# A change to a kernel

A Trainium2 kernel in raw Bass. Each change is traced through the code before it is run; then its result is given, and at the end why.

## The inputs

From the reference program:

~~~python
kernel_name = 'mk_flamingo_gated_d2_seqx_r4_8d3de0'
~~~

The reference program's inputs, by name, type and shape:

~~~text
x: float32 [16, 256, 256]
ctx_1024: float32 [16, 256, 256]
g_xattn: float32 [2]
g_ffn: float32 [2]
L0_xattn_Wq: float32 [256, 256]
L0_xattn_Wk: float32 [256, 256]
L0_xattn_Wv: float32 [256, 256]
L0_ffn_gate_w: float32 [32, 256]
L0_ffn_e_bias: float32 [32]
L0_ffn_up_w: float32 [32, 128, 256]
L0_ffn_down_w: float32 [32, 256, 128]
L0_ffn_shared_up_w: float32 [512, 256]
L0_ffn_shared_down_w: float32 [256, 512]
L1_xattn_wq: float32 [256, 256]
L1_xattn_bq: float32 [256]
L1_xattn_wk: float32 [256, 256]
L1_xattn_bk: float32 [256]
L1_xattn_wv: float32 [256, 256]
L1_xattn_bv: float32 [256]
L1_xattn_wo: float32 [256, 256]
L1_xattn_bo: float32 [256]
L1_ffn_W_fc: float32 [1024, 256]
L1_ffn_W_proj: float32 [256, 1024]
~~~

## The kernel

This version passes the check below. Parts that the changes do not touch are left out, as marked.

~~~python
from contextlib import ExitStack
import numpy as np
import concourse.bass as bass
from concourse import mybir
F32 = mybir.dt.float32
F16 = mybir.dt.float16
I32 = mybir.dt.int32
ALU = mybir.AluOpType
ACT = mybir.ActivationFunctionType
AX_X = mybir.AxisListType.X
P = 128
NB, SEQ, D = 16, 256, 256
DT = D // P
PAIR = 2
T = PAIR * SEQ
TT = T // P
# ... lines 17 to 23 left out
HEADS, HD = 16, 16
# ... lines 25 to 70 left out
class Banks:
    def __init__(self, banks, full, read, steps):
        self.banks, self.full, self.read, self.steps = banks, full, read, list(steps)
    def bank(self, step):
        return self.banks[self.steps.index(step) % len(self.banks)]
    def reader(self, step):
        return self.read[self.steps.index(step) % len(self.banks)]
    def full_at(self, g, step):
        return g * len(self.steps) + self.steps.index(step) + 1
    def read_at(self, g, step, done=1):
        k, n = self.steps.index(step), len(self.banks)
        return HEAD + g * len(range(k % n, len(self.steps), n)) + k // n + done
# ... lines 83 to 107 left out
def by_slot(steps):
    assert len({at for at, _ in steps}) == len(steps)
    return [step for _, step in sorted(steps)]
# ... lines 111 to 158 left out
def build(nc, x, ctx, gates, weights0, weights_r, weights1, consts, ebias, bqk, bv, x_mid, ct_mid, xs, ys, den_mid, out):
    with ExitStack() as whole:
# ... lines 161 to 195 left out
        before = sb("before", [P, GROUPS + 1, EXPERTS], F16, layer0)
# ... lines 197 to 268 left out
        def in_turn(turn, length, steps):
            for at, work, *args in sorted(steps, key=lambda s: s[0]):
# ... lines 271 to 277 left out
        with ExitStack() as first:
# ... lines 279 to 327 left out
            ringf = Banks(psum[2:4], sem("a_front_full"), [sem(f"a_front_read{b}") for b in range(2)],
                          ["k0", "k1", "x0", "x1", "v0", "v1", "q0", "q1"])
# ... lines 330 to 339 left out
            x_high = Signal(sem("a_x_high"), ["x0", "x1"])
# ... lines 341 to 527 left out
            def steps_act(act, g):
                def high_ctx():
                    act.wait_ge(ctx_in, 16 * (g + 1))
                    if g > 0:
                        ringf.wait_full(act, g - 1, "v1")
                        act.wait_ge(ct_out, 16 * g)
                    nc.scalar.activation(ct_hi, ctx_t[:, :, :], ACT.Copy, scale=SX).then_inc(ctx_high.sem, 1)
                def high_x(dt):
                    ringf.wait_full(act, g, f"x{dt}")
                    if g > 0:
                        ringf.wait_full(act, g - 1, "q1")
# ... lines 539 to 547 left out
                def normalise(k):
# ... lines 549 to 551 left out
                    elif g > 0:
                        ringf.wait_full(act, g - 1, "x1")
# ... lines 554 to 1003 left out
                    V.tensor_copy(xt[n % NX][:, 1, :, :].rearrange("p c t -> p (c t)"), turn_bank[1][:, :].bitcast(F16)) \
                     .then_inc(rows_turned[1], 1)
                turned_rows(0)
                for n in range(PAIRS + LAG):
                    if n + 1 < PAIRS:
                        turned_rows(n + 1)
                    if n < PAIRS:
                        dve.wait_ge(relu_done, n + 1)
                        wait(dve, hid_hi_done, n - 1)
                        wait(dve, hid_lo_done, n - 1)
                        V.tensor_tensor(hid[:, n % 2, :], relu[:, n % 2, :], relu[:, n % 2, :], ALU.mult).then_inc(hid_done, 1)
                    if 1 <= n <= PAIRS:
                        m = n - 1
                        dve.wait_ge(hid_hi_done, m + 1)
                        V.tensor_tensor(hid_lo[:, m % NH, :], hid[:, m % 2, :], hid_hi[:, m % NH, :], ALU.subtract) \
                         .then_inc(hid_lo_done, 1)
                    if n >= LAG:
                        tile = 2 * (n - LAG) + 1
                        dve.wait_ge(down_full, tile + 1)
                        wait(dve, stored[tile % NO], 16 * (tile // NO))
                        dve.wait_ge(shared_out, tile // 2 + 1)
                        for h in range(2):
                            ins = V.tensor_scalar(y[:, tile % NO, h, :], y_bank[tile % NY][:, h * D:(h + 1) * D],
                                                  row_share[:, tile // 2 % NS, 1, h:h + 1], None, ALU.mult)
                        ins.then_inc(y_done[1], 1)
                    if 30 <= n < 36:
                        y_rows(n - 30)
                    if n % 8 == 2 and n // 8 < PIECES1:
                        i = n // 8
                        dve.wait_ge(rounded1, i + 1)
                        V.scalar_tensor_tensor(out=w1_lo[:, i * n1:(i + 1) * n1], in0=stage1[i % 2][:, :], scalar=SW,
                                               in1=w1_hi[:, i * n1:(i + 1) * n1], op0=ALU.mult, op1=ALU.subtract) \
                         .then_inc(split1, 1)
            @block.gpsimd
            def _(pool):
                sets = [[pool.alloc_register(f"expert{n}_{i}") for i in range(BATCH_TILES)] for n in range(2)]
                pool.wait_ge(tab_in, 1)
                expert_of = []
                for n in range(PAIRS):
                    if 2 * n % BATCH_TILES == 0:
                        expert_of += entries(pool, 2, 2 * n // BATCH_TILES, sets, EXPERTS - 1)
                    pool.wait_ge(rows_loaded[n % NR], 32 * (n // NR + 1))
                    for j in range(2):
                        wait(pool, y_done[j], n - NS + 1)
                    for j in range(2):
                        ins = nc.gpsimd.tensor_copy(row_share[:, n % NS, j, :].unsqueeze(2),
                                                    rows[n % NR][:, j, :, bass.ds(expert_of[2 * n + j] + D, 1)])
                    ins.then_inc(shared_out, 1)
        layer0.close()
        with ExitStack() as second:
            NXT, NST, NPR, BATCH = 5, 3, 8, 4
            NQ = NB
            x_tok = [sb(f"x1_tok{r}", [P, TT, D], to=second) for r in range(NXT)]
            xn = sb("xn1", [P, TT, D], to=second)
            xn_f = sb("xn1_f", [P, PAIR, D], to=second)
            stats = sb("stats1", [P, TT, 6], to=second)
            moments, moments_f = (sb(f"moments1{n}", [P, TT, 2], to=second) for n in ("", "_f"))
            var_eps, rstd, shift = (sb(f"{n}1", [P, TT], to=second) for n in ("var_eps", "rstd", "shift"))
            var_eps_f, rstd_f, shift_f = (sb(f"{n}1_f", [P, PAIR], to=second) for n in ("var_eps", "rstd", "shift"))
            xt_hi, xt_lo = (sb(f"xt1_{n}", [P, DT, T], F16, second) for n in ("hi", "lo"))
            ct = [sb(f"ct1{p}", [P, 2, DT, T], F16, second) for p in range(2)]
            qk = sb("qk", [P, 2, T], to=second)
            qk_hi, qk_lo = ([sb(f"qk_{n}{p}", [P, 4, T], F16, second) for p in range(2)] for n in ("hi", "lo"))
            v_one = [sb(f"v_one{p}", [P, TT, HEADS, 2 * HD], to=second) for p in range(2)]
            ROLES = 3 * HD
            q_stack, k_stack = ([sb(f"{n}_stack{r}", [P, HEADS // 2, SEQ], F16, second) for r in range(NST)] for n in "qk")
            row_max = [sb(f"row_max{b}", [P, 2, 2, HEADS // 2], to=second) for b in range(PAIR)]
            max_hi, max_lo = (sb(f"max_{n}", [HEADS, SEQ], F16, second) for n in ("hi", "lo"))
            prob = sb("prob", [P, NPR, 2, SEQ], to=second)
            mixed = [sb(f"mixed{b}", [P, 2, 2 * SEQ], to=second) for b in range(PAIR)]
            den = sb("den_rows", [P, 4 * 4 * SEQ // P], to=second)
            den_inv = sb("den_inv", [P, 4 * 4 * SEQ // P], to=second)
            inverse = sb("inverse", [P, 2, 2 * SEQ], to=second)
            att_hi, att_lo = (sb(f"att_{n}", [P, 4, SEQ], F16, second) for n in ("hi", "lo"))
            xf_hi, xf_lo = (sb(f"xf1_{n}", [P, DT, SEQ], F16, second) for n in ("hi", "lo"))
            hid = sb("hid1", [P, 2, 2 * SEQ], to=second)
            hid_hi, hid_lo = (sb(f"hid1_{n}", [P, 2, 2 * SEQ], F16, second) for n in ("hi", "lo"))
            spikes = sb("spikes", [P, 2 * D], to=second)
            LEAST_DRIVE = spike_thresholds()
            heads, pairs = range(HEADS), range(HEADS // 2)
            UPS = FC // 2
# ... lines 1085 to 1091 stand in the diff
            EXP_AT = TURN_AT + 7
            MIXED = EXP_AT + ROW + 2
            DIVIDE = MIXED + 9
            WO_AT = DIVIDE + 5
            F_AT, UP_AT = WO_AT + 7, WO_AT + 9
            DOWN_LAG = 4
            COUNT_AT = UP_AT + 2 * (UPS - 1) + DOWN_LAG + 1
            FIRED_AT = COUNT_AT + 3
            LAST = FIRED_AT + ROW + 1
            BACK = LAST // TURN
            acc, ubank = psum[0], psum[1]
            firsts = Ring(psum[2:4], sem("c_first_full"), [sem(f"c_first_read{b}") for b in range(2)],
                          [(n, h) for n in range(NQ) for h in heads])
            seconds = Ring(psum[4:6], sem("c_second_full"), [sem(f"c_second_read{b}") for b in range(2)],
                           [(n, h) for n in range(NQ) for h in heads])
            front = Ring(psum[6:7], sem("c_front_full"), [sem("c_front_read")],
                         by_slot([(TURN * g + at, (g, s)) for g in range(GROUPS) for s, at in FRONT.items()]
                                 + [(ROW * n + TURN_AT, (n, "turn")) for n in range(NQ)]))
            tail = Ring(psum[7:8], sem("c_tail_full"), [sem("c_tail_read")],
                        by_slot([(ROW * n + at, (n, s)) for n in range(NQ)
                                 for s, at in [("wo", WO_AT), ("f", F_AT)]
                                 + [(f"up{i}", UP_AT + 2 * i) for i in range(UPS)]]))
            ctx_in = [sem(f"c_ctx_in{p}") for p in range(2)]
            x_in, x_out = ([sem(f"c_x_{n}{r}") for r in range(NXT)] for n in ("in", "out"))
            y_added = [sem(f"c_y_added{tt}") for tt in range(TT)]
            var_done, rsqrt, shifted, normed = (Events(sem(f"c_{n}")) for n in ("var", "rsqrt", "shifted", "normed"))
            var_f, rsqrt_f, shifted_f, normed_f = (Events(sem(f"c_{n}_f")) for n in ("var", "rsqrt", "shifted", "normed"))
            x_high = Events(sem("c_x_high"), DT)
            qk_high, qk_low = (Events(sem(f"c_qk_{n}"), 4) for n in ("high", "low"))
            values = Events(sem("c_values"), TT)
            stacked = [sem(f"c_stacked{r}") for r in range(NST)]
            STACKED = 12 * 16
            max_high, max_done = Events(sem("c_max_high")), Events(sem("c_max_done"))
            max_stacked = sem("c_max_stacked")
            mixing, mix_read = Events(sem("c_mixing"), HEADS // BATCH), Events(sem("c_mix_read"), 2)
            den_in, den_saved, inverse_in = sem("c_den_in"), sem("c_den_saved"), sem("c_inverse_in")
            inverted, att_done, att_high, att_low = (Events(sem(f"c_{n}")) for n in ("inverted", "att", "att_high", "att_low"))
            x_mixed, f_high = Events(sem("c_x_mixed")), Events(sem("c_f_high"))
            hid_done, hid_high, hid_low, down_done = (Events(sem(f"c_{n}"), UPS)
                                                      for n in ("hid", "hid_high", "hid_low", "down"))
            counted, fired = Events(sem("c_counted")), Events(sem("c_fired"))
            preset = sem("c_preset")
            block = second.enter_context(nc.Block())
            def turns(eng, steps_of):
                for t in range(GROUPS + BACK):
                    run(iter(range(TURN)), *[in_turn(back, TURN, steps_of(eng, t - back))
                                             for back in range(BACK, -1, -1) if 0 <= t - back < GROUPS])
            def sequences(g):
                return [(PAIR * g + b, ROW * b) for b in range(PAIR)]
            def x_of(n):
                return x_tok[n // PAIR % NXT][:, 2 * (n % PAIR):2 * (n % PAIR) + 2, :]
            def steps_sp(sp, g):
                def load_ctx(g):
                    if g >= 2:
                        front.wait_full(sp, (g - 2, "v1"))
                    sp.dma_start(ct[g % 2][:, :, :, :].rearrange("p n d t -> p (n d t)"), ct_mid[g]).then_inc(ctx_in[g % 2], 16)
                def load_x(g):
                    wait(sp, x_out[g % NXT], 16 * PAIR * (g // NXT))
                    sp.dma_start(x_tok[g % NXT][:, :, :], x_mid[g]).then_inc(x_in[g % NXT], 16)
                def stack(n, to, first, roles):
                    sp.wait_ge(qk_low.sem, qk_low.at(g, first + 1))
                    if n >= NST:
                        seconds.wait_full(sp, (n - NST, HEADS - 1))
                    else:
                        sp.wait_ge(preset, 1)
                    cols = slice(n % PAIR * SEQ, (n % PAIR + 1) * SEQ)
                    for m in range(2):
                        for r, part in enumerate(roles):
                            sp.dma_start(to[n % NST][64 * m + r * HD:64 * m + (r + 1) * HD, :, :],
                                         part[g % 2][:, first + m, cols]).then_inc(stacked[n % NST], 16)
                def stack_max(n):
                    sp.wait_ge(max_done.sem, max_done.at(n))
                    for m in range(2):
                        for r, part in enumerate((max_hi, max_lo)):
                            at = 64 * m + ROLES + r
                            sp.dma_start(q_stack[n % NST][at:at + 1, :, :], part[8 * m:8 * m + 8, :]).then_inc(max_stacked, 16)
                def load_den(n):
                    sp.wait_ge(mix_read.sem, mix_read.at(n, 1))
                    sp.dma_start(den[:, :], mixed[n % PAIR][HD:HD + 97:32, :, :]).then_inc(den_in, 16)
                def save_den(n):
                    sp.wait_ge(inverted.sem, inverted.at(n))
                    sp.dma_start(den_mid[n % PAIR].rearrange("c (r k) -> (c r) k", k=den.shape[1]), den_inv[:, :]) \
                      .then_inc(den_saved, 16)
                def spread_den(n):
                    sp.wait_ge(den_saved, 16 * (n + 1))
                    for c in range(4):
                        sp.dma_start(inverse[32 * c:32 * c + 32, :, :].rearrange("p n q -> p (n q)"),
                                     den_mid[n % PAIR, c].partition_broadcast(32)).then_inc(inverse_in, 16)
                def store_x(n):
                    sp.wait_ge(fired.sem, fired.at(n))
                    b = n % PAIR
                    sp.dma_start(out[g][:, 2 * b:2 * b + 2, :], x_of(n)).then_inc(x_out[g % NXT], 16)
                steps = []
                if g + 1 < GROUPS:
                    steps += [(8, load_x, g + 1), (10, load_ctx, g + 1)]
                for n, late in sequences(g):
                    steps += [(FRONT["q1"] - 2 + late, stack, n, k_stack, 0, (qk_hi, qk_hi, qk_lo)),
                              (FRONT["q1"] + 1 + late, stack, n, q_stack, 2, (qk_hi, qk_lo, qk_hi)),
                              (TURN_AT + 3 + late, stack_max, n), (MIXED + .5 + late, load_den, n),
                              (MIXED + 3 + late, save_den, n), (MIXED + 5 + late, spread_den, n),
                              (FIRED_AT + 1 + late, store_x, n)]
                return steps
            @block.sync
            def _(sp):
                sp.dma_start(ct[0][:, :, :, :].rearrange("p n d t -> p (n d t)"), ct_mid[0]).then_inc(ctx_in[0], 16)
                sp.dma_start(x_tok[0][:, :, :], x_mid[0]).then_inc(x_in[0], 16)
                turns(sp, steps_sp)
                for r in range(NXT):
                    sp.wait_ge(x_out[r], 16 * PAIR * len(range(r, GROUPS, NXT)))
            def steps_pe(pe, g):
                p = g % 2
                ct_hi, ct_lo = (ct[p][:, n, :, :] for n in range(2))
                def project(s, m, a_hi, a_lo):
                    front.wait_free(pe, (g, f"{s}{m}"))
                    if s == "k":
                        pe.wait_ge(ctx_in[p], 16 * (g // 2 + 1))
                    else:
                        front.wait_read(pe, (g, "x1"))
                    product(pe, front.bank((g, f"{s}{m}"))[:, :],
                            [(weight(w_hi, f"w{s}1", dt * D + m * P, P), weight(w_lo, f"w{s}1", dt * D + m * P, P),
                              a_hi[:, dt, :], a_lo[:, dt, :]) for dt in range(DT)]).then_inc(front.full, 1)
                def turn_x(dt):
                    pe.wait_ge(normed.sem, normed.at(g))
                    front.wait_free(pe, (g, f"x{dt}"))
                    transposes(pe, front.bank((g, f"x{dt}")), xn, dt).then_inc(front.full, 1)
                def values_of(n):
                    front.wait_free(pe, (g, f"v{n}"))
                    for half in range(2):
                        tt = 2 * n + half
                        mm = product(pe, front.bank((g, f"v{n}"))[:, half * D:(half + 1) * D],
                                     [(ct_hi[:, dt, tt * P:(tt + 1) * P], ct_lo[:, dt, tt * P:(tt + 1) * P],
                                       weight(w_hi, "wv1", dt * D, D), weight(w_lo, "wv1", dt * D, D))
                                      for dt in range(DT)])
                    mm.then_inc(front.full, 1)
                def maxima(n, j):
                    if j == 0:
                        pe.wait_ge(stacked[n % NST], STACKED * (n // NST + 1))
                    for m in range(2):
                        firsts.wait_free(pe, (n, 2 * j + m))
                    for qt in range(2):
                        for m in range(2):
                            rows = slice(64 * m, 64 * m + ROLES)
                            mm = pe.matmul(firsts.bank((n, 2 * j + m))[:, qt * SEQ:(qt + 1) * SEQ],
                                           q_stack[n % NST][rows, j, qt * P:(qt + 1) * P], k_stack[n % NST][rows, j, :],
                                           start=True, stop=True, tile_position=(64 * m, 0))
                            if qt == 1:
                                mm.then_inc(firsts.full, 1)
                def turn_max(n):
                    for h in (HEADS - 2, HEADS - 1):
                        firsts.wait_read(pe, (n, h))
                    front.wait_free(pe, (n, "turn"))
                    for qt in range(2):
                        mm = pe.transpose(front.bank((n, "turn"))[0:HEADS, qt * P:(qt + 1) * P],
                                          row_max[n % PAIR][:, qt, :, :].rearrange("p m j -> p (m j)"), ident)
                    mm.then_inc(front.full, 1)
                def scores(n, j):
                    if j == 0:
                        pe.wait_ge(max_stacked, 64 * (n + 1))
                    for m in range(2):
                        seconds.wait_free(pe, (n, 2 * j + m))
                    for kt in range(2):
                        for m in range(2):
                            rows = slice(64 * m, 64 * m + ROLES + 2)
                            mm = pe.matmul(seconds.bank((n, 2 * j + m))[:, kt * SEQ:(kt + 1) * SEQ],
                                           k_stack[n % NST][rows, j, kt * P:(kt + 1) * P], q_stack[n % NST][rows, j, :],
                                           start=True, stop=True, tile_position=(64 * m, 0))
                            if kt == 1:
                                mm.then_inc(seconds.full, 1)
                def mix(n, i):
                    b, half = n % PAIR, i % 2
                    if (n, i) == (0, 0):
                        pe.wait_ge(preset, 2)
                    if i == 0:
                        pe.wait_ge(values.sem, values.at(g, 2 * b + 1))
                    if half == 0:
                        wait(pe, mix_read.sem, mix_read.at(n, i // 2) - 1)
                    for h in range(BATCH * i + BATCH - 2, BATCH * (i + 1)):
                        seconds.wait_read(pe, (n, h))
                    for kt in range(2):
                        for c in range(BATCH):
                            mm = pe.matmul(ubank[32 * c:32 * c + 32, half * SEQ:(half + 1) * SEQ],
# ... lines 1273 to 1314 left out
                steps = ([(FRONT[f"k{m}"], project, "k", m, ct_hi, ct_lo) for m in range(2)]
                         + [(FRONT[f"x{dt}"], turn_x, dt) for dt in range(DT)]
                         + [(FRONT[f"q{m}"], project, "q", m, xt_hi, xt_lo) for m in range(2)]
                         + [(FRONT[f"v{n}"], values_of, n) for n in range(2)])
                for n, late in sequences(g):
                    steps += ([(EXP_AT + 2 * j + late, scores, n, j) for j in pairs]
                              + [(EXP_AT + BATCH * i + 5 + late, mix, n, i) for i in range(HEADS // BATCH)]
                              + [(MAX_AT + 2 * j + late, maxima, n, j) for j in pairs]
                              + [(TURN_AT + late, turn_max, n), (WO_AT + late, project_out, n), (F_AT + late, turn_f, n)]
                              + [(UP_AT + 2 * i + late, up, n, i) for i in range(UPS)]
                              + [(UP_AT + 2 * i + DOWN_LAG + late, down, n, i) for i in range(UPS)])
                return steps
# ... lines 1327 to 1329 left out
            def steps_act(act, g):
                p = g % 2
                def biased(s, m, first, bias):
# ... lines 1333 to 1342 left out
                    nc.scalar.activation(qk_hi[p][:, first + m, :], qk[:, m, :], ACT.Copy).then_inc(qk_high.sem, 1)
                def normalise():
                    act.wait_ge(shifted.sem, shifted.at(g))
                    if g > 0:
                        front.wait_full(act, (g - 1, "x1"))
# ... lines 1348 to 1402 left out
                steps = ([(FRONT[f"k{m}"] + 1, biased, "k", m, 0, 2) for m in range(2)]
                         + [(NORM_X + 5, normalise)]
                         + [(FRONT[f"x{dt}"] + .5, high_x, dt) for dt in range(DT)]
                         + [(FRONT[f"q{m}"] + .5, biased, "q", m, 2, 0) for m in range(2)])
                for n, late in sequences(g):
                    steps += ([(TURN_AT + 1 + late, high_max, n)]
                              + [(EXP_AT + 2 * j + 1 + late, exponents, n, j) for j in pairs]
                              + [(EXP_AT + 8 * (half + 1) + 2 + late, evacuate, n, half) for half in range(2)]
                              + [(DIVIDE + 1 + late, high_att, n), (WO_AT + 5 + late, normalise_f, n), (F_AT + 1 + late, high_f, n)]
                              + [(UP_AT + 2 * i + 1 + late, step, n, i) for i in range(UPS) for step in (rectify, square, high)])
                return steps
# ... lines 1414 to 1417 left out
            def steps_dve(dve, g):
# ... lines 1419 to 1442 left out
                def low_qk(m, first):
                    dve.wait_ge(qk_high.sem, qk_high.at(g, first + m))
                    V.tensor_tensor(qk_lo[p][:, first + m, :], qk[:, m, :], qk_hi[p][:, first + m, :], ALU.subtract) \
# ... lines 1446 to 1479 left out
                    V.tensor_tensor(mixed[n % PAIR][:, :, :], mixed[n % PAIR][:, :, :], inverse[:, :, :], ALU.mult) \
                     .then_inc(att_done.sem, 1)
                def low_att(n):
                    dve.wait_ge(att_high.sem, att_high.at(n))
                    V.tensor_tensor(att_lo[:, :, :].rearrange("p n q -> p (n q)"),
                                    mixed[n % PAIR][:, :, :].rearrange("p n q -> p (n q)"),
                                    att_hi[:, :, :].rearrange("p n q -> p (n q)"), ALU.subtract).then_inc(att_low.sem, 1)
                def add_attention(n):
                    tail.wait_full(dve, (n, "wo"))
                    V.scalar_tensor_tensor(out=x_of(n), in0=tail.bank((n, "wo"))[:, :].rearrange("p (q d) -> p q d", q=2),
                                           scalar=step_of[:, 2:3], in1=x_of(n), op0=ALU.mult, op1=ALU.add) \
                     .then_inc(tail.reader((n, "wo")), 1)
                def moments_of_f(n):
                    tail.wait_read(dve, (n, "wo"))
                    wait(dve, normed_f.sem, normed_f.at(n) - 1)
                    moments_of(x_of(n), PAIR, moments_f, var_eps_f, var_f)
                def shift_of_f(n):
                    dve.wait_ge(rsqrt_f.sem, rsqrt_f.at(n))
                    V.scalar_tensor_tensor(out=shift_f[:, :], in0=moments_f[:, 0:PAIR, 0], scalar=-1.0, in1=rstd_f[:, :],
                                           op0=ALU.mult, op1=ALU.mult).then_inc(shifted_f.sem, 1)
                def low_f(n):
                    dve.wait_ge(f_high.sem, f_high.at(n))
                    V.scalar_tensor_tensor(out=xf_lo[:, :, :].rearrange("p d q -> p (d q)"), in0=tail.bank((n, "f"))[:, :],
                                           scalar=SX, in1=xf_hi[:, :, :].rearrange("p d q -> p (d q)"),
                                           op0=ALU.mult, op1=ALU.subtract).then_inc(tail.reader((n, "f")), 1)
                def low_hid(n, i):
                    dve.wait_ge(hid_high.sem, hid_high.at(n, i))
                    V.tensor_tensor(hid_lo[:, i % 2, :], hid[:, i % 2, :], hid_hi[:, i % 2, :], ALU.subtract) \
                     .then_inc(hid_low.sem, 1)
                def count(n):
                    dve.wait_ge(down_done.sem, down_done.at(n, UPS - 1))
                    V.tensor_scalar(spikes[:, :], acc[:, :], LEAST_DRIVE[0] * (SW * SF), None, ALU.is_ge)
                    for least in LEAST_DRIVE[1:]:
                        dve.drain()
                        ins = V.scalar_tensor_tensor(out=spikes[:, :], in0=acc[:, :], scalar=least * (SW * SF),
                                                     in1=spikes[:, :], op0=ALU.is_ge, op1=ALU.add)
                    ins.then_inc(counted.sem, 1)
                def add_spikes(n):
                    dve.wait_ge(counted.sem, counted.at(n))
                    V.scalar_tensor_tensor(out=x_of(n), in0=spikes[:, :].rearrange("p (q d) -> p q d", q=2),
                                           scalar=step_of[:, 3:4], in1=x_of(n), op0=ALU.mult, op1=ALU.add) \
                     .then_inc(fired.sem, 1)
                steps = ([(NORM_X, moments_x), (NORM_X + 4, shift_x)]
                         + [(FRONT[f"k{m}"] + 2, low_qk, m, 0) for m in range(2)]
                         + [(FRONT[f"x{dt}"] + 1, low_x, dt) for dt in range(DT)]
                         + [(FRONT[f"q{m}"] + 1.5, low_qk, m, 2) for m in range(2)]
                         + [(FRONT[f"v{n}"] + 1, add_bias_v, n) for n in range(2)])
                for n, late in sequences(g):
                    steps += ([(MAX_AT + 2 * j + 1 + late, row_maxima, n, j) for j in pairs]
                              + [(TURN_AT + 2 + late, low_max, n), (MIXED + 3 + late, invert, n), (DIVIDE + late, divide, n),
                                 (DIVIDE + 2 + late, low_att, n), (WO_AT + 1 + late, add_attention, n),
                                 (WO_AT + 1 + late, moments_of_f, n), (WO_AT + 4 + late, shift_of_f, n),
                                 (F_AT + 1.5 + late, low_f, n)]
                              + [(UP_AT + 2 * i + 3 + late, low_hid, n, i) for i in range(UPS)]
                              + [(COUNT_AT + late, count, n), (FIRED_AT + late, add_spikes, n)])
                return steps
            @block.vector
            def _(dve):
                for t in k_stack:
                    ins = V.memset(t[:, :, :], SM)
                ins.then_inc(preset, 1)
                for t in v_one:
                    ins = V.memset(t[:, :, :, HD:], 1.0)
                ins.then_inc(preset, 1)
                turns(dve, steps_dve)
            def add_routed(pool, g, k, tt):
                if k == 0:
                    pool.wait_ge(x_in[g % NXT], 16 * (g // NXT + 1))
                else:
                    pool.wait_ge(y_added[tt], 16 * (TOP_K * g + k))
                nc.gpsimd.indirect_dma_start(x_tok[g % NXT][:, tt, :], None, ys[:, :],
                                             bass.IndirectOffsetOnAxis(y_row[:, g * TT + tt, k:k + 1], axis=0),
                                             compute_op=ALU.add).then_inc(y_added[tt], 16)
            def steps_pool(pool, g):
                def power_x():
                    pool.wait_ge(var_done.sem, var_done.at(g))
                    nc.gpsimd.tensor_tensor(rstd[:, :], var_eps[:, :], minus_half[:, :], ALU.pow).then_inc(rsqrt.sem, 1)
                def power_f(n):
                    pool.wait_ge(var_f.sem, var_f.at(n))
                    nc.gpsimd.tensor_tensor(rstd_f[:, :], var_eps_f[:, :], minus_half[:, 0:PAIR], ALU.pow) \
# ... lines 1560 to 1566 stand in the diff
                return steps
            @block.gpsimd
            def _(pool):
                for s in stored:
                    pool.wait_ge(s, 16 * TILES // len(stored))
                pool.wait_ge(y_row_in, 1)
                for k in range(TOP_K):
                    for tt in range(TT):
                        add_routed(pool, 0, k, tt)
                turns(pool, steps_pool)
def kernel(**inputs):
    import concourse.bacc as _bacc
    from concourse.bass_utils import run_bass_kernel_spmd as _run
    a = {k: np.asarray(v) for k, v in inputs.items()}
    def tokens(v):
        return np.ascontiguousarray(v.reshape(GROUPS, TT, P, D).transpose(0, 2, 1, 3))
    def rows(w, cols=None):
        w = w if cols is None else w[:, cols]
        return w.reshape(DT, P, -1).transpose(1, 0, 2).reshape(P, -1)
    def up(w):
        return w.reshape(-1, P, DT, P).transpose(3, 0, 2, 1).reshape(P, -1)
    def down(w):
        return w.reshape(D, -1, P).transpose(2, 1, 0).reshape(P, -1)
    halves = np.concatenate([np.arange(0, D, 2), np.arange(1, D, 2)])
    by_place = np.arange(D).reshape(HEADS // 2, 2, HD).transpose(1, 2, 0).reshape(D)
    wo = a["L1_xattn_wo"].reshape(4, 4, HD, D).transpose(1, 2, 0, 3)
    wo_rows = np.zeros((4, 2 * HD, 4, D), np.float32)
    wo_rows[:, :HD] = wo
    wo_rows[0, HD, 0] = a["L1_xattn_bo"]
    packed = (
        [rows(a["L0_xattn_Wq"], halves), rows(a["L0_xattn_Wk"], halves), rows(a["L0_xattn_Wv"]),
         rows(a["L0_ffn_gate_w"].T),
         up(a["L0_ffn_shared_up_w"]), down(a["L0_ffn_shared_down_w"])],
        [rows(a["L1_xattn_wq"], by_place), rows(a["L1_xattn_wk"], by_place), rows(a["L1_xattn_wv"]),
         wo_rows.reshape(P, 4 * D), up(a["L1_ffn_W_fc"]), down(a["L1_ffn_W_proj"])],
    )
    for ws, n in zip(packed, WCOLS):
        ws.append(np.zeros((P, n - sum(w.shape[1] for w in ws)), np.float32))
    routed = np.concatenate([up(a["L0_ffn_up_w"].reshape(EXPERTS * P, D)).reshape(P, EXPERTS, DT * P),
                             a["L0_ffn_down_w"].transpose(2, 0, 1)], axis=2)
    routed = routed.reshape(P, EXPERTS // AT_ONCE, AT_ONCE * RCOLS).transpose(1, 0, 2)
    bqk = np.stack([a[n][by_place].reshape(2, P) for n in ("L1_xattn_bq", "L1_xattn_bk")]).reshape(4, P).T
    arrays = {
        "x": tokens(a["x"]), "ctx": a["ctx_1024"].reshape(GROUPS, T, DT, P).transpose(0, 3, 2, 1),
        "gates": np.stack([a["g_xattn"], a["g_ffn"]], axis=1).reshape(4),
        "weights0": np.concatenate(packed[0], axis=1), "weights_r": routed, "weights1": np.concatenate(packed[1], axis=1),
        "consts": constants(),
        "ebias": a["L0_ffn_e_bias"], "bqk": bqk, "bv": a["L1_xattn_bv"],
    }
    arrays = {f"in_{k}": np.ascontiguousarray(v) for k, v in arrays.items()}
    nc = _bacc.Bacc("TRN2", target_bir_lowering=False, num_devices=1)
    aps = [nc.dram_tensor(k, v.shape, F32, kind="ExternalInput").ap() for k, v in arrays.items()]
    x_mid = nc.dram_tensor("x_mid", (GROUPS, P, TT, D), F32, kind="Internal").ap()
    ct_mid = nc.dram_tensor("ct_mid", (GROUPS, P, 2 * DT * T), F16, kind="Internal").ap()
    xs = nc.dram_tensor("xs", (EXPERTS * ROOM, ROW_COLS), F32, kind="Internal").ap()
    ys = nc.dram_tensor("ys", (TILES * TILE, D), F32, kind="Internal").ap()
    out = nc.dram_tensor("out_x", (GROUPS, P, TT, D), F32, kind="ExternalOutput").ap()
    den_mid = nc.dram_tensor("den_mid", (PAIR, 4, 4 * SEQ), F32, kind="Internal").ap()
    build(nc, *aps, x_mid, ct_mid, xs, ys, den_mid, out)
    r = _run(nc, [arrays], core_ids=[0])
    got = r.results[0]["out_x"]
    return got.reshape(GROUPS, P, TT, D).transpose(0, 2, 1, 3).reshape(NB, SEQ, D)
~~~

## The check

Each version is built for the chip and then run in the instruction-level simulator with its race detector on. The run must end, and the outputs must be finite and agree with the reference within bounds. A version can fail by a data race, a semaphore race, a deadlock, NaN or inf, wrong values, a read of memory that it has not written, or a refusal by the build. The simulator fills memory that was never written with NaN and refuses most reads of bytes that still belong to an earlier tile.

## Change 1, to the kernel above

~~~diff
--- before.py
+++ after.py
@@ -1085,7 +1085,6 @@
             ROW = 16
             TURN = PAIR * ROW
             NORM_X = 11
-            GATHER_AT = NORM_X + 2
             FRONT = {"k0": 4, "k1": 7, "x0": 19, "x1": 21, "q0": 23, "q1": 25, "v0": 27, "v1": 29}
             MAX_AT = TURN
             TURN_AT = MAX_AT + ROW
@@ -1560,7 +1559,8 @@
                       .then_inc(rsqrt_f.sem, 1)
                 steps = [(NORM_X + 1, power_x)]
                 if g + 1 < GROUPS:
-                    steps += [(GATHER_AT + 3 * k + .75 * tt, add_routed, pool, g + 1, k, tt)
+                    first = NORM_X + 2 if g == 0 else 0
+                    steps += [(first + (TT * k + tt) / 2, add_routed, pool, g + 1, k, tt)
                               for k in range(TOP_K) for tt in range(TT)]
                 for n, late in sequences(g):
                     steps += [(WO_AT + 2 + late, power_f, n)]
~~~

### Trace

1. Hunk 1 removes the constant `GATHER_AT` (13). Hunk 2 moves the pool steps `add_routed(pool, g + 1, k, tt)`. They stood at 13 + 3k + .75tt. They now stand at 13 + (4k + tt)/2 for g = 0 and at (4k + tt)/2 for g >= 1. The places touched are `x_tok[(g+1) % 5]`, `x_in`, `y_added[0..3]`, and the pool order against `power_x` (12) and `power_f`. No buffer, shape or operand changes.

2. Is a name lost? The printed use of `GATHER_AT` is replaced in the same diff, and `first` is a local number. The sort key is still a number. The comprehension keeps k outer and tt inner, so for each tt, k = 0 is still issued before k = 1.

3. Positions modulo TURN = 32: TURN_AT = 48, EXP_AT = 55, MIXED = 73, DIVIDE = 82, WO_AT = 87. `power_f` stands at 89, slot 25 two turns later, and for b = 1 at 105, slot 9 three turns later. `power_x(g)` stands at slot 12 of turn g.

4. Can the early gather deadlock? At slot 0 of turn g the pool waits for `x_in[(g+1) % NXT]`, fed by `load_x(g+1)` at SP slot 8 of turn g. SP work before that is `stack_max` at 67 (slot 3) and `stack` at 39 (slot 7). The latter, with n = 2g-1, waits for `seconds` of (2g-4, 15), whose scores are PE work at 69, slot 5. The pool work these chains need, such as `power_f` at slots 25 and 9 of earlier turns, is already ahead in the queue.

5. `load_x(g+1)` also waits for `x_out` of group g-4. Its `store_x` depends on FIRED_AT, whose FC is in a left-out line. Its `power_f` for b = 1 ran at slot 9 of turn g-1, so the pool has already passed it. No cycle appears in the printed positions.

6. Is `x_tok` overwritten too soon? The k = 0 gather waits for `16 * (g // NXT + 1)` on the slot's own `x_in`, and the load waited for both stores of the old tenant. For g+1 = 5: slot 0, `x_in` >= 32, `x_out` >= 32. The slot is free and loaded before the accumulate.

7. Within a group, k >= 1 waits for `y_added[tt]` >= 16(TOP_K·g + k), so accumulates into the same bytes are ordered.

8. What orders one group's last increment on `y_added[tt]` before the next group's first? The k = 0 branch waits only for `x_in`, never for `y_added`. Before the change, `power_x(g)` stood at 12 and the gathers of g+1 from 13. `power_x` does `pool.wait_ge(var_done.sem, var_done.at(g))`, and that variance comes from reading all of x(g), which has to follow the gathers of g. That wait closed the gap. The DVE lines of `moments_x` are left out.

9. First trips now. Turn 0: `power_x(0)` at 12, then gathers of group 1 from 13; still closed. Turn 1: gathers of group 2 from slot 0, while `power_x(1)` comes at 12. Between the last gather of group 1 and the first of group 2 the pool has no wait implying `var_done.at(1)`; early back-group steps concern group 0.

10. Does `x_in` for group 2 imply it through SP? SP work up to slot 8 of turn 1 concerns k projections of group 0 and older attention. `moments_x(1)` is DVE slot 11 of turn 1, later. A middle turn, g = 4, behaves alike: gathers of 5 wait for x(5), while DVE observes the y additions of 4 only at its slot 11. The last issuing turn, g = 6 of 8, has the same order.

11. Could queue order serve? The Trainium skill's DMA page states that two DMAs on the same queue are not ordered in completion, and that two in flight sharing one semaphore let a wait pass on mixed increments. On `y_added[tt]`, the completion threshold of group 1 is 16·2·TOP_K; part of the last gather of group 1 plus early increments of group 2's k = 0 can reach it. The pool's own k = 1 wait in group 2 suffers the same mixing.

12. Ranking: deadlock, slot reuse and naming close. The open fault is the shared semaphore with increments of two groups unordered, from turn 1 on. In time the older gather will usually have landed, so values may look right, but the ordering is absent. The forecast is a semaphore race; the doubt is how strictly same-queue increments are judged.

Verdict before the run: it fails with a semaphore race (chance of passing: 27 in 100).

### Result

The version failed with a semaphore race.

~~~text
SemaphoreRace: DVE (I-24488) waits for semaphore $215 c_y_added0 >= 192, which can be met by Pool (I-26115) (incremented it to 112), Pool (I-26131) (incremented it to 128), Pool (I-26147) (incremented it to 144), Pool (I-26163) (incremented it to 160), Pool (I-26179) (incremented it to 176), Pool (I-26195) (incremented it to 192) and also by Pool (I-26115) (incremented it to 112), Pool (I-26131) (incremented it to 128), Pool (I-26147) (incremented it to 144), Pool (I-26163) (incremented it to 160), Pool (I-26179) (incremented it to 176), Pool (I-26195) (incremented it to 192), Pool (I-26211) (incremented it to 208), Pool (I-26227) (incremented it to 224), Pool (I-26243) (incremented it to 240): on hardware the wait may pass after either.
~~~

## Trying a fix

Steps 8 and 9 found it. With `TOP_K` = 6, 192 is `y_added[0]` after groups 0 and 1; 112 to 192 are group 1's gathers, 208 to 240 are group 2's. The k = 0 branch must wait for the previous groups' total, 16 * TOP_K * g.

~~~diff
--- before.py
+++ after.py
@@ -1545,6 +1545,5 @@
                 if k == 0:
                     pool.wait_ge(x_in[g % NXT], 16 * (g // NXT + 1))
-                else:
-                    pool.wait_ge(y_added[tt], 16 * (TOP_K * g + k))
+                wait(pool, y_added[tt], 16 * (TOP_K * g + k))
                 nc.gpsimd.indirect_dma_start(x_tok[g % NXT][:, tt, :], None, ys[:, :],
                                              bass.IndirectOffsetOnAxis(y_row[:, g * TT + tt, k:k + 1], axis=0),
~~~

Every gather now follows all earlier increments of its `y_added[tt]`, so 208 is ordered after the increments that the wait for 192 counted. For g = 0 and k = 0 the count is 0, which `wait` already receives for `x_out`. Each new wait rests only on gathers earlier in the pool queue, so it closes no cycle. What remains is a second fault of the early positions that the first hid, in left-out lines; that seems unlikely. Chance of passing: 90 in 100.

The patched version passed the check.

The pass confirms that waiting for the previous total orders the counts, and that no deadlock or second fault lay behind; the patched version was not run on a chip. It cures the fault and keeps the early positions. It gives up overlap between one group's last gather and the next group's first on one `tt`. "The k = 0 branch must wait" is too strong: the old positions, behind the wait of `power_x(g)` on `var_done`, order the counts as well, but they take the early positions back. `TOP_K` = 6 rests on a left-out line.

## Why change 1 failed

For a wait for at least a count, an increment that it did not count is safe when it is ordered after the wait, or after the increments that the wait counted. The message and the Trainium skill's DMA page give the reason: engine completions of two DMAs in flight can mix. Before the change, `var_done` gave the first order. On a chip DVE could otherwise read `x_tok` before the last addition lands (not run).

The trace in hindsight. The forecast of the trace was right. Step 8 decided it, with step 9's order of slots. Step 8 inferred the DVE read from left-out `moments_x`; the message confirms a DVE wait on `c_y_added0`.

Step 9 is false in "early back-group steps concern group 0": in turn 1 Pool has no such step before slot 12, as `power_f` of group 0 first comes at 89, turn 2 slot 25. Step 10 is false in "older attention": in turn 1 nothing older than group 0 exists. Neither alters the finding.

Step 11 is false in its last sentence: the k = 1 wait of group 2 asks for 16(2·TOP_K + 1), which is every increment issued on `y_added[tt]` up to then, so it cannot pass before the last gather of group 1 has landed. The mixing touches the DVE wait, whose threshold is one gather lower.

The result settles step 12's doubt: same-queue increments are not treated as ordered. Steps 4 and 5 found no deadlock, step 5 leaning on left-out FC; the patched version keeps the early positions and ran to its end, which bears them out.

To carry over. When DMAs that count on one cumulative semaphore are issued earlier, check that the issuing engine still waits first either for the full count of the previous batch or for something that follows the consumer's wait on it; here the wait on the new buffer's load gave neither.
